# A change to a kernel

A Trainium2 kernel in raw Bass. Each change is traced through the code before it is run; then its result is given, and at the end why.

## The inputs

From the reference program:

~~~python
kernel_name = 'mk_macaron_d2_jaxref_r8_5292e3'
~~~

The reference program's inputs, by name, type and shape:

~~~text
L0_attn_x: float32 [2, 512, 512]
L0_attn_norm_w: float32 [512]
L0_attn_in_proj_w: float32 [18560, 512]
L0_attn_conv_w: float32 [10240, 4]
L0_attn_conv_b: float32 [10240]
L0_attn_dt_bias: float32 [128]
L0_attn_A_log: float32 [128]
L0_attn_Dp: float32 [128]
L0_attn_gnorm_w: float32 [8192]
L0_attn_out_proj_w: float32 [512, 8192]
L0_ffn_w1: int32 [5504, 64]
L0_ffn_s1: float32 [11008]
L0_ffn_w2: int32 [5504, 64]
L0_ffn_s2: float32 [11008]
L0_ffn_w3: int32 [5504, 64]
L0_ffn_s3: float32 [11008]
L1_attn_Wq: float32 [512, 512]
L1_attn_Wk: float32 [128, 512]
L1_attn_Wv: float32 [128, 512]
L1_attn_Wo: float32 [512, 512]
L1_ffn_Wq: float32 [64, 512]
L1_ffn_Wr: float32 [48, 64]
L1_ffn_aux_keys: float32 [128, 64]
L1_ffn_aux_values: float32 [128, 512]
L1_ffn_Wvd: float32 [32, 512]
L1_ffn_Wvu: float32 [512, 32]
L1_ffn_Wu1: float32 [128, 512]
L1_ffn_bu1: float32 [128]
L1_ffn_Wu2: float32 [1, 128]
L1_ffn_bu2: float32 [1]
L1_ffn_gate_w1: float32 []
L1_ffn_gate_bias: float32 []
L1_ffn_log_rel: float32 [128]
~~~

## The kernel

This version passes the check below. Parts that the changes do not touch are left out, as marked.

~~~python
# ... lines 1 to 3 stand in the diff
import concourse.bass as bass
from concourse import mybir
from concourse.alu_op_type import AluOpType as ALU
F32 = mybir.dt.float32
F32R = mybir.dt.float32r
I32 = mybir.dt.int32
ACT = mybir.ActivationFunctionType
AX = mybir.AxisListType
P = 128
SEQS, SEQ, D = 2, 512, 512
TOK = SEQS * SEQ
NT = TOK // P
# ... lines 16 to 19 left out
HEADS, HD, GROUPS, STATE, TAPS, CHUNK = 128, 64, 8, 128, 4, 128
# ... lines 21 to 23 left out
GT = GW // P
# ... lines 25 to 27 left out
class Chip:
# ... lines 29 to 34 left out
    def sb(self, name, shape, dtype=F32):
        return self.ctx.enter_context(self.nc.sbuf_tensor(self.prefix + name, shape, dtype))
# ... lines 37 to 43 left out
        self.hi, self.lo, self.hi_read = hi, lo, hi[:].bitcast(F32)
# ... lines 45 to 48 left out
class Chain:
    def __init__(self, eng, sem, base=0):
        self.eng, self.sem, self.base, self.n = eng, sem, base, 0
    def step(self, ins):
        ins.then_inc(self.sem, 1)
        self.n += 1
    def wait(self):
        self.eng.wait_ge(self.sem, self.base + self.n)
    def link(self, ins):
        self.step(ins)
        self.wait()
def norm_transpose(nc, g, name, dst, xn, rms_w=None, var_out=None):
    x, ps, ident, nhalf = g["x"], g["ps"], g["ident"], g["nhalf"]
    with ExitStack() as ctx:
# ... lines 63 to 66 left out
        rstd = c.sb("rstd", [P, NT])
# ... lines 68 to 165 left out
def q4_ffn(nc, g, name):
    x, ps, d = g["x"], g["ps"], g["dram"]
    with ExitStack() as ctx:
# ... lines 169 to 202 left out
        with nc.Block() as block:
            @block.sync
            def _(e):
                e.dma_start(shifts[:], d["shifts"]).then_inc(sh_in, 16)
                for u in range(NW):
# ... lines 208 to 211 left out
                    rv, sv = view(raw[:, n, :], u), view(scl[:, n, :], u)
# ... lines 213 to 328 left out
    x, ps, d, ident, ones, nhalf = g["x"], g["ps"], g["dram"], g["ident"], g["ones"], g["nhalf"]
# ... lines 330 to 547 left out
def attention(nc, g, name):
    x, ps, psum, d, ident = g["x"], g["ps"], g["psum"], g["dram"], g["ident"]
    QT = SEQ // P
    QPK = NH // NKV
    PAIRS = NH // 2
# ... lines 553 to 557 left out
    HALF = PAIRS // 2
    SCALE = AHD ** -0.5
    with ExitStack() as ctx:
# ... lines 561 to 600 left out
        with nc.Block() as block:
# ... lines 602 to 616 left out
            def _(e):
# ... lines 618 to 624 left out
                with e.Fori(0, SEQS) as b:
# ... lines 626 to 676 left out
                    def turn(m):
                        qt, u = divmod(m, PAIRS)
                        e.wait_ge(exped, b * M + m + 1 + CR)
                        e.wait_ge(pt_act, b * M + m + CR)
                        e.wait_ge(pt_dve, b * M + m + CR)
                        for h in range(2):
                            for t in range(qt + 1):
                                last = e.transpose(psum[:, 4 + h, t * P:(t + 1) * P],
                                                   pr[:, m % 2, h, t * P:(t + 1) * P], ident[:])
                        last.then_inc(turned, 1)
# ... lines 687 to 736 left out
            def _(e):
# ... lines 738 to 747 left out
                with e.Fori(0, SEQS) as b:
# ... lines 749 to 771 left out
                    for m in range(M + 7):
                        if m < M:
# ... lines 774 to 778 left out
                            for h in range(2):
                                hd = 2 * (m % PAIRS) + h
                                last = e.activation(pr[:, m % 2, h, 0:n], psum[:, 2 * (m % 2) + h, 0:n], ACT.Exp,
                                                    bias=nm[:, m % 2, h:h + 1], scale=SCALE,
# ... lines 783 to 798 left out
            def _(e):
# ... lines 800 to 807 left out
                with e.Fori(0, SEQS) as b:
# ... lines 809 to 853 left out
                    for m in range(M + 8):
# ... lines 855 to 862 left out
                        if k is not None and k % 2 == 1:
# ... lines 864 to 866 left out
                            e.tensor_tensor(xv, xv, ps[7], ALU.add).then_inc(x_done, 1)
                    assert ch.n == NC
UNITS = GROUPS * GT
HALF = SEQ // 2
WCOL = HALF + P
# ... lines 872 to 893 stand in the diff
    NRAW, NSPLIT = 4, 4
    with ExitStack() as ctx:
        c_ = Chip(nc, ctx, name)
        hT = c_.pair("hT", [P, DT, TOK])
        ts = c_.sb("ts", [P, NT, 2, HEADS])
        td = c_.sb("td", [P, SEQS * 2, HEADS])
# ... lines 900 to 915 left out
        mask = c_.sb("mask", [P, WCOL])
        cw = c_.sb("cw", [P, GROUPS, 2 + GT, TAPS + 1])
        dgn = c_.sb("dgn", [P, GROUPS, GT, 2])
        hid = c_.sb("hid", [P, 3, SEQS, SEQ])
        bc = c_.sb("bc", [P, 2, SEQS, SEQ])
        gate = c_.sb("gate", [P, 2, SEQS, SEQ])
        z = c_.sb("z", [P, GT, SEQS, SEQ])
        ssq = c_.sb("ssq", [P, SEQS, SEQ])
        zs = c_.pair("zs", [P, 2, SEQ])
        A = c_.sb("A", [P, 2, 2, SEQ])
# ... lines 926 to 958 stand in the diff
            @block.sync
            def _(e):
                def source(kind, n, *rest):
# ... lines 962 to 964 left out
                def load(k):
                    if k >= len(plan.tiles):
                        return
                    if k >= NRAW:
                        e.wait_ge(s["w_lo"], k - NRAW + 1)
                    src = source(*plan.tiles[k])
                    dst = raw[:, k % NRAW, :]
                    if len(src.shape) == 3:
                        dst = dst.rearrange("p (a n) -> p a n", a=DT)
                    e.dma_start(dst, src).then_inc(raw_in[k % NRAW], 16)
                def load_sums(m):
                    if m >= 2 * UNITS:
                        return
                    if m >= 2:
                        e.wait_ge(s["sub_a"] if m % 2 else s["sub_d"], m // 2)
                    ap = bass.AP(tensor=a_dram.tensor, offset=m // 2 * 2 * TOK + m % 2 * SEQ,
                                 ap=[[0, P], [TOK, 2], [1, SEQ]])
                    e.dma_start(A[:, m % 2], ap).then_inc(A_in[m % 2], 16)
                def load_starts(u):
# ... lines 984 to 990 stand in the diff
                        e.dma_start(Eb[HD * h:HD * h + HD, u % 2], ap).then_inc(E_in[u % 2], 16)
                load(0)
                e.dma_start(cw[:], d["conv"].rearrange("g p a k -> p g a k")).then_inc(s["cw_in"], 16)
# ... lines 994 to 1000 left out
                e.dma_start(dgn[:], d["dgn"].rearrange("g p a k -> p g a k")).then_inc(s["const_in"], 16)
                load_starts(0)
                load_starts(1)
                for k in range(4, 8):
                    load(k)
                for item in (("B", 0), ("C", 0), ("h", 0), ("h", 1)):
# ... lines 1007 to 1037 stand in the diff
                        begin(*item)
                        e.wait_ge(s["w_lo"], k + 1)
                    wh, wl = (t[:, k % NSPLIT, :].rearrange("p (a n) -> p a n", a=DT) for t in (w.hi, w.lo))
# ... lines 1041 to 1043 left out
                                       a == 0, a == DT - 1)
                    if b == 1:
                        last.then_inc(s["full"], 1)
# ... lines 1047 to 1053 stand in the diff
                        e.matmul(out[:, c, 0:HALF], bc[:, 0, b, q:q + P], bc[:, 1, b, q:q + HALF],
                                 start=True, stop=True)
                        last = e.matmul(out[:, c, HALF:WCOL], bc[:, 0, b, q + P:q + HALF],
                                        bc[:, 1, b, q + P:q + HALF], start=True, stop=True)
                    last.then_inc(s["full"], 1)
                def turn_b(grp):
                    begin("bt", grp)
                    out = banks("bt", grp)[:, 0]
                    for t in range(4):
# ... lines 1063 to 1115 stand in the diff
                    out = banks("sum", grp)[:, 0]
                    for t in range(NT):
                        b, q = divmod(t, 4)
                        last = e.matmul(out[:, t:t + 1], ssq[:, b, q * P:(q + 1) * P], ones[:, 0:1],
                                        start=True, stop=True)
                    last.then_inc(s["full"], 1)
                def out_part(grp, p, i):
                    k, q = plan.tile["o", grp, p, i], part(grp, p, i)
# ... lines 1124 to 1131 stand in the diff
                        sl = (slice(None), q % 2, slice(t * P, (t + 1) * P))
                        last = matmul3(e, ps[4 + t], zs.hi[sl], zs.lo[sl], w.hi[:, k % NSPLIT, :],
                                       w.lo[:, k % NSPLIT, :], i == 0, i == GT - 1)
                    last.then_inc(s["out_used"], 1)
# ... lines 1136 to 1181 stand in the diff
                    return hid[:, n % 3] if kind == "h" else bc[:, 0 if kind == "B" else 1]
                def taps(kind, n):
# ... lines 1184 to 1186 left out
                def split(k):
                    if k >= len(plan.tiles):
                        return
                    e.wait_ge(raw_in[k % NRAW], 16 * (k // NRAW + 1))
                    e.copy(w.hi[:, k % NSPLIT, :], raw[:, k % NRAW, :]).then_inc(s["w_hi"], 1)
# ... lines 1192 to 1198 stand in the diff
                    split(plan.tile[kind, n] + 4)
                def silu(kind, n):
# ... lines 1201 to 1206 stand in the diff
                        e.wait_ge(s["gated"], u - 1)
                        e.wait_ge(s["added"], adds(u - 2))
                    e.activation(gate[:, u % 2], banks("g", u), ACT.Silu).then_inc(free[pair_of("g", u)], 1)
                    split(plan.tile["g", u] + 4)
                def differences(m, blocks):
                    u, b = divmod(m, 2)
                    for c, h, j in blocks:
# ... lines 1214 to 1235 stand in the diff
                        e.wait_ge(*filled("sum", u // GT - 1))
                    dst = ssq[:] if u % GT == 0 else gate[:, u % 2]
                    e.activation(dst, z[:, u % GT], ACT.Square).then_inc(s["squared"], 1)
                def z_part(grp, p, i):
                    q = part(grp, p, i)
                    e.wait_ge(s["gated"], grp * GT + i + 1)
                    if q >= 2:
                        e.wait_ge(s["out_used"], q - 1)
                    e.activation(zs.hi[:, q % 2, :], z[:, i, p, :], ACT.Copy, scale=dgn[:, grp, i, 1:2]
                                 ).then_inc(s["z_hi"], 1)
                def after_part(grp, p, i):
                    e.wait_ge(s["out_used"], part(grp, p, i) + 1)
                    split(plan.tile["o", grp, p, i] + 4)
                for k in range(4):
                    split(k)
# ... lines 1251 to 1310 stand in the diff
                    if k >= len(plan.tiles):
                        return
# ... lines 1313 to 1325 stand in the diff
                    t = z[:, u % GT]
                    e.tensor_tensor(t, t, gate[:, u % 2], ALU.mult).then_inc(s["gated"], 1)
                def add_squares(u):
                    e.wait_ge(s["squared"], u + 1)
                    if u % GT == 0:
                        return
# ... lines 1332 to 1397 stand in the diff
                    e.tensor_tensor(cb[:, b], banks("cb", grp, b)[:, :, 0:WCOL],
                                    mask[:, :].unsqueeze(1).to_broadcast([P, 2, WCOL]), ALU.mult
                                    ).then_inc(free[pair_of("cb", grp, b)], 1)
                def products(m):
                    e.wait_ge(s["exped"], m + 1)
                    if m % (2 * GT) < 2:
                        e.wait_ge(*freed("cb", m // (2 * GT), m % 2))
# ... lines 1405 to 1427 stand in the diff
                    e.scalar_tensor_tensor(zs.lo[:, q % 2, :], z[:, i, p, :], dgn[:, grp, i, 1:2],
                                           zs.hi_read[:, q % 2, :], ALU.mult, ALU.subtract).then_inc(s["z_lo"], 1)
                def means(grp):
                    e.wait_ge(*filled("sum", grp))
                    e.tensor_scalar(sv[:], banks("sum", grp)[:, 0, 0:NT], 1.0 / GW, EPS, ALU.mult, ALU.add
                                    ).then_inc(free[pair_of("sum", grp)], 1)
                def outputs(grp, p):
                    e.wait_ge(s["out_used"], part(grp, p, GT - 1) + 1)
                    e.wait_ge(s["rstd_ready"], grp + 1)
                    for t in range(4):
# ... lines 1438 to 1488 stand in the diff
    w, ws = c_.sb("w", [P, DT, HEADS]), c_.pair("ws", [P, DT, HEADS])
    hp = c_.sb("hp", [P, 2])
    A = c_.sb("A", [P, 1])
# ... lines 1492 to 1494 left out
    w_in, mm, zz_ready, az_ready, ez_ready, w1_ready, ln_ready, a_ready, acs_ready, e_ready, dif, dec_ready, turned, \
        copied, stored, dve, init, w_hi, w_lo = (
# ... lines 1497 to 1500 left out
    with nc.Block() as block:
# ... lines 1502 to 1511 left out
        def _(e):
# ... lines 1513 to 1517 left out
                                   a == DT - 1)
                last.then_inc(mm, 1)
# ... lines 1520 to 1527 stand in the diff
            for t in range(2 * SEQS):
                q = t // 2 * SEQ + t % 2 * P
                last = e.transpose(psum[:, 6, t * P:(t + 1) * P], dec[:, q:q + P], ident[:])
            last.then_inc(turned, 1)
        @block.vector
        def _(e):
# ... lines 1534 to 1558 left out
            for n in range(4):
                e.wait_ge(turned, n + 1)
                src = ps[2 + n].rearrange("p (t h) -> p t h", t=4)
# ... lines 1562 to 1579 left out
def build(nc, d, out, stages):
    ctx = ExitStack()
    with ctx:
        c = Chip(nc, ctx, "s_")
        g = {"dram": d, "x": c.sb("x", [P, NT, D]), "ident": c.sb("ident", [P, P]), "ones": c.sb("ones", [P, P]),
             "nhalf": c.sb("nhalf", [P, 16]),
             "psum": ctx.enter_context(nc.psum_tensor("psum", [P, 8, 512], F32))}
# ... lines 1587 to 1609 left out
def shape_constants():
# ... lines 1611 to 1613 left out
    hi, lo = (0, 4), (28, 28)
# ... lines 1615 to 1700 left out
~~~

## The check

Each version is built for the chip and then run in the instruction-level simulator with its race detector on. The run must end, and the outputs must be finite and agree with the reference within bounds. A version can fail by a data race, a semaphore race, a deadlock, NaN or inf, wrong values, a read of memory that it has not written, or a refusal by the build. The simulator fills memory that was never written with NaN and refuses most reads of bytes that still belong to an earlier tile. The race detector takes semaphore waits and drains, with what follows from them, as order. Queue order serves between TensorE's matmuls and transposes, except in the row-tile case below; on another engine it does not order a compute instruction's write after an earlier compute instruction's read, whatever the distance. It also counts as data races, when nothing orders them, two engines on one PSUM bank and 32-partition quadrant, reads included; two matmuls from different row tiles of one tiling mode into one bank and quadrant; and two Pool instructions in which different Q7 cores both read or both write the same 16 partitions, the cores being counted from each operand's start partition. A wait on an engine's compute instruction covers its earlier compute instructions. Most reads of SBUF or PSUM bytes last written under another tensor's name are refused, padding included.

## Change 1, to the kernel above

~~~diff
--- before.py
+++ after.py
@@ -1,3 +1,4 @@
+import itertools
 import math
 from contextlib import ExitStack
 import numpy as np
@@ -872,22 +873,32 @@
 class Plan:
     def __init__(self):
         tiles = [("B", 0), ("C", 0), ("h", 0), ("h", 1), ("g", 0)]
-        uses = tiles + [("cb", 0, 0), ("cb", 0, 1), ("bt", 0)]
+        uses = tiles + [("t", 0), ("cb", 0, 0), ("cb", 0, 1), ("bt", 0)]
         for u in range(UNITS):
             new = [t for t in (("h", u + 2), ("g", u + 1)) if t[1] < UNITS]
-            tiles, uses = tiles + new, uses + new
+            tiles = tiles + new
+            uses = uses + ([("t", u + 1)] if u + 1 < UNITS else []) + new
             if u % GT == GT - 1:
                 grp = u // GT
-                more = grp + 1 < GROUPS
-                tiles = tiles + ([("B", grp + 1)] if more else []) + [("o", grp, 0, i) for i in range(GT)]
-                tiles = tiles + ([("C", grp + 1)] if more else []) + [("o", grp, 1, i) for i in range(GT)]
-                uses = uses + ([("B", grp + 1)] if more else []) + [("sum", grp)]
-                if more:
-                    uses = uses + [("C", grp + 1), ("cb", grp + 1, 0), ("cb", grp + 1, 1), ("bt", grp + 1)]
+                both = [("B", grp + 1), ("C", grp + 1)] if grp + 1 < GROUPS else []
+                tiles = tiles + both + [("o", grp, p, i) for p in range(SEQS) for i in range(GT)]
+                uses = uses + both + [("sum", grp)]
+                if both:
+                    uses = uses + [("cb", grp + 1, 0), ("cb", grp + 1, 1), ("bt", grp + 1)]
         self.tiles = tiles
         self.tile = {t: n for n, t in enumerate(tiles)}
+        self.uses = uses
         self.use = {t: n for n, t in enumerate(uses)}
         self.conv = {t: n for n, t in enumerate(t for t in tiles if t[0] in "BCh")}
+        order = [("B", 0), ("C", 0), ("h", 0)]
+        for u in range(UNITS - 1):
+            order += [("h", u + 1)] + ([("B", u // GT + 1), ("C", u // GT + 1)] if u % GT == GT - 1 else [])
+        self.active = {t: n for n, t in enumerate(order)}
+        self.frees = {}
+        count = [0, 0]
+        for n, t in enumerate(uses):
+            count[n % 2] += t[0] != "t"
+            self.frees[t] = count[n % 2]
 def mamba(nc, g, name):
     x, ps, psum, d, ident, ones, nhalf = (g[n] for n in ("x", "ps", "psum", "dram", "ident", "ones", "nhalf"))
     plan = Plan()
@@ -926,33 +937,37 @@
         L = c_.sb("L", [P, 3, 2, 2, WCOL])
         cb = c_.sb("cb", [P, SEQS, 2, WCOL])
         bt = c_.sb("bt", [P, SEQS, 2, STATE])
-        hc = c_.sb("hc", [P, 2, 4, P])
-        hcw = c_.sb("hcw", [P, 2, 2, P])
+        hc = c_.sb("hc", [P, NT, P])
+        hcw = c_.sb("hcw", [P, 2 * SEQS, P])
         Eb = c_.sb("Eb", [P, 2, SEQS, HALF])
         yo = c_.sb("yo", [P, SEQS, HALF])
-        prev = c_.sb("prev", [STATE, P])
+        prev = c_.sb("prev", [STATE, SEQS, P])
+        zero = c_.sb("zero", [P, 1])
         sv, rstd = c_.sb("sv", [P, NT]), c_.sb("rstd", [P, NT])
-        names = ("const_in", "cw_in", "full", "w_hi", "w_lo", "tapped", "active", "turned", "hc_ready", "hcw_ready", "sub_d",
-                 "sub_a", "exped", "m_ready", "state", "prev_ready", "y_done", "o_done", "combined", "gated",
-                 "squared", "added", "rstd_ready", "z_hi", "z_lo", "out_used", "out_read", "dve")
+        names = ("const_in", "cw_in", "full", "w_hi", "w_lo", "tapped", "active", "hc_ready", "hcw_ready", "sub_d",
+                 "sub_a", "exped", "m_ready", "state", "prev_ready", "y_done", "o_done", "skipped", "yo_ready",
+                 "combined", "gated", "squared", "added", "rstd_ready", "z_hi", "z_lo", "out_used", "out_read", "dve")
         s = {n: c_.sem(n) for n in names}
         free = [c_.sem(f"free{i}") for i in range(2)]
         raw_in = [c_.sem(f"raw_in{i}") for i in range(NRAW)]
         A_in = [c_.sem(f"A_in{i}") for i in range(2)]
         E_in = [c_.sem(f"E_in{i}") for i in range(2)]
-        CONST_IN = 16 * 4
+        CONST_IN = 16 * 3 + 1
         def pair_of(*item):
             return plan.use[item] % 2
         def banks(*item):
             n = 2 * pair_of(*item)
             return psum[:, n:n + 2, :]
         def freed(*item):
-            n = plan.use[item]
-            return free[n % 2], n // 2 + 1
+            if item[0] == "t":
+                return s["hc_ready"], item[1] + 1
+            return free[plan.use[item] % 2], plan.frees[item]
         def filled(*item):
             return s["full"], plan.use[item] + 1
         def adds(u):
             return u // GT * (GT - 1) + u % GT
+        def token_tile(b, c, j):
+            return 4 * c + 2 * b + j
         def part(grp, p, i):
             return (grp * 2 + p) * GT + i
         with nc.Block() as block:
@@ -984,7 +999,7 @@
                     if u >= UNITS:
                         return
                     if u >= 2:
-                        e.wait_ge(s["combined"], u - 1)
+                        e.wait_ge(s["yo_ready"], u - 1)
                     for h in range(2):
                         ap = bass.AP(tensor=e_dram.tensor, offset=(2 * u + h) * TOK + HALF,
                                      ap=[[0, HD], [SEQ, SEQS], [1, HALF]])
@@ -1007,31 +1022,31 @@
                     load(plan.tile[item] + 8)
                 load_sums(2)
                 load_sums(3)
+                load_sums(4)
                 for u in range(UNITS):
+                    grp = u // GT
+                    load_starts(u + 2)
+                    load_sums(2 * u + 5)
+                    load_sums(2 * u + 6)
                     if u % GT or u == 0:
                         load(plan.tile["g", u] + 8)
-                    load_sums(2 * u + 4)
                     if u + 2 < UNITS:
                         load(plan.tile["h", u + 2] + 8)
-                    load_sums(2 * u + 5)
-                    load_starts(u + 2)
-                    if u % GT == GT - 1:
-                        grp = u // GT
-                        if u + 1 < UNITS:
-                            load(plan.tile["g", u + 1] + 8)
-                            load(plan.tile["B", grp + 1] + 8)
+                    if u % GT < GT - 1:
+                        continue
+                    if u + 1 < UNITS:
+                        load(plan.tile["g", u + 1] + 8)
+                        load(plan.tile["B", grp + 1] + 8)
+                        load(plan.tile["C", grp + 1] + 8)
+                    for p in range(SEQS):
                         for i in range(GT):
-                            load(plan.tile["o", grp, 0, i] + 8)
-                        if u + 1 < UNITS:
-                            load(plan.tile["C", grp + 1] + 8)
-                        for i in range(GT):
-                            load(plan.tile["o", grp, 1, i] + 8)
+                            load(plan.tile["o", grp, p, i] + 8)
             @block.tensor
             def _(e):
                 def begin(*item):
                     n = plan.use[item]
                     if n >= 2:
-                        e.wait_ge(free[n % 2], n // 2)
+                        e.wait_ge(*freed(*plan.uses[n - 2]))
                 def project(item, b):
                     k = plan.tile[item]
                     if b == 0:
@@ -1047,7 +1062,7 @@
                 def inner(grp, b):
                     begin("cb", grp, b)
                     if b == 0:
-                        e.wait_ge(s["active"], plan.conv["C", grp] + 1)
+                        e.wait_ge(s["active"], plan.active["C", grp] + 1)
                     out = banks("cb", grp, b)
                     for c in range(2):
                         q = c * HALF
@@ -1063,53 +1078,56 @@
                         b, j = divmod(t, 2)
                         last = e.transpose(out[:, t * P:(t + 1) * P], bc[:, 0, b, j * P:(j + 1) * P], ident[:])
                     last.then_inc(s["full"], 1)
-                def turn(u, b):
-                    m = 2 * u + b
-                    if b == 0:
-                        e.wait_ge(s["active"], plan.conv["h", u] + 1)
-                        if u and u % GT == 0:
+                def turn(u):
+                    begin("t", u)
+                    e.wait_ge(s["active"], plan.active["h", u] + 1)
+                    out = banks("t", u)
+                    for b in range(SEQS):
+                        for n in range(4):
+                            c, j = divmod(n, 2)
+                            last = e.transpose(out[:, c, (2 * b + j) * P:(2 * b + j + 1) * P],
+                                               hid[:, u % 3, b, n * P:(n + 1) * P], ident[:])
+                    last.then_inc(s["full"], 1)
+                def states(u):
+                    e.wait_ge(s["hcw_ready"], u + 1)
+                    if u % GT == 0:
+                        e.wait_ge(*freed("bt", u // GT))
+                        if u:
                             e.wait_ge(s["out_read"], 8 * (u // GT) - 3)
-                    if m:
-                        e.wait_ge(s["prev_ready"], m)
-                    for t in range(4):
-                        last = e.transpose(psum[:, 4, t * P:(t + 1) * P], hid[:, u % 3, b, t * P:(t + 1) * P],
-                                           ident[:])
-                    last.then_inc(s["turned"], 1)
-                def state(u, b):
-                    m = 2 * u + b
-                    e.wait_ge(s["hcw_ready"], m + 1)
-                    if b == 0 and u % GT == 0:
-                        e.wait_ge(*freed("bt", u // GT))
-                    for j in range(2):
-                        last = e.matmul(psum[:, 4, 0:P], bt[:, b, j, :], hcw[:, m % 2, j, :], start=j == 0, stop=j == 1)
+                    for b in range(SEQS):
+                        for j in range(2):
+                            last = e.matmul(psum[:, 4, b * P:(b + 1) * P], bt[:, b, j, :], hcw[:, 2 * b + j, :],
+                                            start=j == 0, stop=j == 1)
                     last.then_inc(s["state"], 1)
                 def within(u, b):
                     m = 2 * u + b
                     e.wait_ge(s["m_ready"], m + 1)
                     if u:
-                        e.wait_ge(s["combined"], u)
+                        e.wait_ge(s["skipped"], u)
                     if u and u % GT == 0:
                         e.wait_ge(s["out_read"], 8 * (u // GT) - 2 + b)
                     for c in range(2):
                         q = c * HALF
                         for h in range(2):
                             lo = HD * h
-                            e.matmul(psum[lo:lo + HD, 5 + b, q:q + HALF], hc[:, m % 2, 2 * c, lo:lo + HD],
+                            e.matmul(psum[lo:lo + HD, 5 + b, q:q + HALF], hc[:, token_tile(b, c, 0), lo:lo + HD],
                                      L[:, m % 3, c, h, 0:HALF], start=True, stop=False)
                         for h in range(2):
                             lo = HD * h
-                            last = e.matmul(psum[lo:lo + HD, 5 + b, q + P:q + HALF], hc[:, m % 2, 2 * c + 1, lo:lo + HD],
+                            last = e.matmul(psum[lo:lo + HD, 5 + b, q + P:q + HALF],
+                                            hc[:, token_tile(b, c, 1), lo:lo + HD],
                                             L[:, m % 3, c, h, HALF:WCOL], start=False, stop=True)
                     last.then_inc(s["y_done"], 1)
-                def carried(u, b):
-                    m = 2 * u + b
-                    e.wait_ge(s["prev_ready"], m + 1)
+                def carried(u):
+                    e.wait_ge(s["prev_ready"], u + 1)
                     if u:
-                        e.wait_ge(s["combined"], u)
+                        e.wait_ge(s["yo_ready"], u)
                     if u and u % GT == 0:
                         e.wait_ge(s["out_read"], 8 * (u // GT))
-                    e.matmul(psum[:, 7, b * HALF:(b + 1) * HALF], prev[:], bc[:, 1, b, HALF:SEQ],
-                             start=True, stop=True).then_inc(s["o_done"], 1)
+                    for b in range(SEQS):
+                        last = e.matmul(psum[:, 7, b * HALF:(b + 1) * HALF], prev[:, b, :], bc[:, 1, b, HALF:SEQ],
+                                        start=True, stop=True)
+                    last.then_inc(s["o_done"], 1)
                 def sums(grp):
                     begin("sum", grp)
                     e.wait_ge(s["added"], adds(grp * GT + GT - 1))
@@ -1124,8 +1142,8 @@
                     e.wait_ge(s["w_lo"], k + 1)
                     e.wait_ge(s["z_lo"], q + 1)
                     if i == 0 and p == 0:
-                        e.wait_ge(s["combined"], (grp + 1) * GT)
-                        e.wait_ge(s["prev_ready"], 2 * (grp + 1) * GT)
+                        e.wait_ge(s["skipped"], (grp + 1) * GT)
+                        e.wait_ge(s["yo_ready"], (grp + 1) * GT)
                     for t in range(4):
                         if i == 0 and p == 1:
                             e.wait_ge(s["out_read"], 8 * grp + t + 1)
@@ -1136,46 +1154,39 @@
                 for item in (("B", 0), ("C", 0), ("h", 0), ("h", 1), ("g", 0)):
                     project(item, 0)
                     project(item, 1)
+                turn(0)
                 inner(0, 0)
                 inner(0, 1)
                 turn_b(0)
                 for u in range(UNITS):
                     grp = u // GT
-                    turn(u, 0)
-                    if u + 2 < UNITS:
-                        project(("h", u + 2), 0)
-                    state(u, 0)
+                    more = grp + 1 < GROUPS
+                    states(u)
                     within(u, 0)
-                    turn(u, 1)
-                    if u + 2 < UNITS:
-                        project(("h", u + 2), 1)
-                    carried(u, 0)
-                    state(u, 1)
                     within(u, 1)
+                    carried(u)
                     if u + 1 < UNITS:
-                        project(("g", u + 1), 0)
-                    carried(u, 1)
-                    if u + 1 < UNITS:
-                        project(("g", u + 1), 1)
+                        turn(u + 1)
+                    for item in (("h", u + 2), ("g", u + 1)):
+                        if item[1] < UNITS:
+                            project(item, 0)
+                            project(item, 1)
                     if u % GT < GT - 1:
                         continue
-                    if grp + 1 < GROUPS:
-                        project(("B", grp + 1), 0)
-                        project(("B", grp + 1), 1)
+                    if more:
+                        for item in (("B", grp + 1), ("C", grp + 1)):
+                            project(item, 0)
+                            project(item, 1)
                     for i in range(GT):
                         out_part(grp, 0, i)
-                        if i == 5:
+                        if i == 2:
                             sums(grp)
-                    if grp + 1 < GROUPS:
-                        project(("C", grp + 1), 0)
-                        project(("C", grp + 1), 1)
+                    if more:
+                        inner(grp + 1, 0)
+                        inner(grp + 1, 1)
+                        turn_b(grp + 1)
                     for i in range(GT):
                         out_part(grp, 1, i)
-                        if i == 5 and grp + 1 < GROUPS:
-                            inner(grp + 1, 0)
-                            inner(grp + 1, 1)
-                    if grp + 1 < GROUPS:
-                        turn_b(grp + 1)
             @block.scalar
             def _(e):
                 def target(kind, n):
@@ -1192,7 +1203,7 @@
                 def newest_tap(kind, n):
                     e.wait_ge(*filled(kind, n))
                     if kind == "h" and n >= 3:
-                        e.wait_ge(s["combined"], n - 2)
+                        e.wait_ge(s["skipped"], n - 2)
                     grp, i = taps(kind, n)
                     e.activation(target(kind, n), banks(kind, n), ACT.Identity, bias=cw[:, grp, i, TAPS:TAPS + 1],
                                  scale=cw[:, grp, i, TAPS - 1:TAPS]).then_inc(s["tapped"], 1)
@@ -1201,6 +1212,10 @@
                     e.wait_ge(*freed(kind, n))
                     t = target(kind, n)
                     e.activation(t, t, ACT.Silu).then_inc(s["active"], 1)
+                def turned_b(grp):
+                    e.wait_ge(*filled("bt", grp))
+                    e.copy(bt[:].rearrange("p b j n -> p (b j n)"), banks("bt", grp)[:, 0]
+                           ).then_inc(free[pair_of("bt", grp)], 1)
                 def gate_silu(u):
                     e.wait_ge(*filled("g", u))
                     if u >= 2:
@@ -1214,22 +1229,20 @@
                         lo, to = (0, HALF) if j == 0 else (P, HALF)
                         last = e.activation(L[:, m % 3, c, h, (0 if j == 0 else HALF):(HALF if j == 0 else WCOL)],
                                             A[:, m % 2, h, c * HALF + lo:c * HALF + to], ACT.Relu,
-                                            bias=ts[:, 4 * b + 2 * c + j, 1, 2 * u + h:2 * u + h + 1], scale=-1.0)
+                                            bias=ts[:, token_tile(b, c, j), 1, 2 * u + h:2 * u + h + 1], scale=-1.0)
                     return last
-                def first_differences(m):
+                def all_differences(m):
                     e.wait_ge(A_in[m % 2], 16 * (m // 2 + 1))
                     if m >= 3:
                         e.wait_ge(s["y_done"], m - 2)
-                    differences(m, [(0, 0, 0), (0, 0, 1), (0, 1, 0), (0, 1, 1)])
-                def last_differences(m):
-                    differences(m, [(1, 0, 0), (1, 0, 1), (1, 1, 0), (1, 1, 1)]).then_inc(s["sub_a"], 1)
+                    differences(m, itertools.product(range(2), repeat=3)).then_inc(s["sub_a"], 1)
                 def decay(m):
                     e.wait_ge(s["sub_a"] if m % 2 else s["sub_d"], m // 2 + 1)
                     t = L[:, m % 3].rearrange("p c h i -> p (c h i)")
                     e.activation(t, t, ACT.Exp, scale=-1.0 if m % 2 else 1.0).then_inc(s["exped"], 1)
-                def pass_state(m):
-                    e.wait_ge(s["state"], m + 1)
-                    e.copy(prev[:], psum[:, 4, 0:P]).then_inc(s["prev_ready"], 1)
+                def pass_states(u):
+                    e.wait_ge(s["state"], u + 1)
+                    e.copy(prev[:].rearrange("p b n -> p (b n)"), psum[:, 4, 0:SEQS * P]).then_inc(s["prev_ready"], 1)
                 def square(u):
                     e.wait_ge(s["gated"], u + 1)
                     if u % GT == 0 and u:
@@ -1251,60 +1264,50 @@
                 e.wait_ge(s["cw_in"], 16)
                 for item in (("B", 0), ("C", 0), ("h", 0), ("h", 1)):
                     newest_tap(*item)
-                first_differences(1)
-                last_differences(1)
+                for item in (("B", 0), ("C", 0), ("h", 0)):
+                    silu(*item)
+                gate_silu(0)
+                all_differences(1)
                 decay(0)
                 decay(1)
-                for item in (("B", 0), ("C", 0), ("h", 0), ("h", 1)):
-                    silu(*item)
-                gate_silu(0)
-                e.wait_ge(*filled("bt", 0))
-                e.copy(bt[:].rearrange("p b j n -> p (b j n)"), banks("bt", 0)[:, 0]).then_inc(free[pair_of("bt", 0)], 1)
+                turned_b(0)
                 for u in range(UNITS):
                     grp, i = divmod(u, GT)
+                    more = grp + 1 < GROUPS
+                    if u + 1 < UNITS:
+                        silu("h", u + 1)
+                    pass_states(u)
                     if i:
                         gate_silu(u)
-                    pass_state(2 * u)
                     if u + 1 < UNITS:
                         decay(2 * u + 2)
-                        first_differences(2 * u + 3)
-                    if i:
-                        square(u - 1)
+                        all_differences(2 * u + 3)
                     if u + 2 < UNITS:
                         newest_tap("h", u + 2)
-                    pass_state(2 * u + 1)
                     if u + 1 < UNITS:
-                        last_differences(2 * u + 3)
                         decay(2 * u + 3)
-                    if u + 2 < UNITS:
-                        silu("h", u + 2)
+                    square(u)
                     if i < GT - 1:
                         continue
-                    more = grp + 1 < GROUPS
                     if more:
                         gate_silu(u + 1)
                     z_part(grp, 0, 0)
                     z_part(grp, 0, 1)
                     if more:
                         newest_tap("B", grp + 1)
-                    square(u)
+                        newest_tap("C", grp + 1)
+                        silu("B", grp + 1)
                     for i in range(GT):
+                        z_part(grp, (i + 2) // GT, (i + 2) % GT)
                         after_part(grp, 0, i)
-                        z_part(grp, (i + 2) // GT, (i + 2) % GT)
-                        if i == 1 and more:
-                            silu("B", grp + 1)
-                    if more:
-                        newest_tap("C", grp + 1)
-                    for i in range(GT):
-                        after_part(grp, 1, i)
-                        if i + 2 < GT:
-                            z_part(grp, 1, i + 2)
                         if i == 2 and more:
                             silu("C", grp + 1)
                     if more:
-                        e.wait_ge(*filled("bt", grp + 1))
-                        e.copy(bt[:].rearrange("p b j n -> p (b j n)"), banks("bt", grp + 1)[:, 0]
-                               ).then_inc(free[pair_of("bt", grp + 1)], 1)
+                        turned_b(grp + 1)
+                    for i in range(GT):
+                        if i + 2 < GT:
+                            z_part(grp, 1, i + 2)
+                        after_part(grp, 1, i)
             @block.gpsimd
             def _(e):
                 def low(k):
@@ -1313,13 +1316,16 @@
                     e.wait_ge(s["w_hi"], k + 1)
                     e.tensor_tensor(w.lo[:, k % NSPLIT, :], raw[:, k % NRAW, :], w.hi_read[:, k % NSPLIT, :],
                                     ALU.subtract).then_inc(s["w_lo"], 1)
-                def to_end(m):
-                    u, b = divmod(m, 2)
-                    e.wait_ge(s["hc_ready"], m + 1)
-                    e.tensor_tensor(hcw[:, m % 2].rearrange("p j (h n) -> p j h n", h=2),
-                                    hc[:, m % 2, 0:2].rearrange("p j (h n) -> p j h n", h=2),
-                                    td[:, 2 * b:2 * b + 2, 2 * u:2 * u + 2].unsqueeze(3).to_broadcast([P, 2, 2, HD]),
+                def to_end(u):
+                    e.wait_ge(s["hc_ready"], u + 1)
+                    e.tensor_tensor(hcw[:].rearrange("p t (h n) -> p t h n", h=2),
+                                    hc[:, 0:2 * SEQS].rearrange("p t (h n) -> p t h n", h=2),
+                                    td[:, :, 2 * u:2 * u + 2].unsqueeze(3).to_broadcast([P, 2 * SEQS, 2, HD]),
                                     ALU.mult).then_inc(s["hcw_ready"], 1)
+                def add_carried(u):
+                    e.wait_ge(s["yo_ready"], u + 1)
+                    t = z[:, u % GT, :, HALF:]
+                    e.tensor_tensor(t, t, yo[:], ALU.add).then_inc(s["combined"], 1)
                 def gate_product(u):
                     e.wait_ge(s["combined"], u + 1)
                     e.wait_ge(*freed("g", u))
@@ -1332,66 +1338,63 @@
                     if u % GT > 1:
                         e.wait_ge(s["added"], adds(u) - 1)
                     e.tensor_tensor(ssq[:], ssq[:], gate[:, u % 2], ALU.add).then_inc(s["added"], 1)
-                e.memset(mask[:, P:HALF], 1.0).then_inc(s["const_in"], 16)
+                e.memset(mask[:, P:HALF], 1.0).then_inc(s["const_in"], 1)
                 for k in range(8):
                     low(k)
+                to_end(0)
                 for u in range(UNITS):
                     grp, i = divmod(u, GT)
+                    more = grp + 1 < GROUPS
+                    add_carried(u)
+                    if u + 1 < UNITS:
+                        to_end(u + 1)
+                    gate_product(u)
                     if i or u == 0:
                         low(plan.tile["g", u] + 4)
-                    to_end(2 * u)
-                    if i:
-                        gate_product(u - 1)
-                    to_end(2 * u + 1)
                     if u + 2 < UNITS:
                         low(plan.tile["h", u + 2] + 4)
-                    if i:
-                        add_squares(u - 1)
+                    add_squares(u)
                     if i < GT - 1:
                         continue
-                    more = grp + 1 < GROUPS
                     if more:
                         low(plan.tile["g", u + 1] + 4)
-                    gate_product(u)
-                    if more:
                         low(plan.tile["B", grp + 1] + 4)
-                    add_squares(u)
-                    for i in range(GT):
-                        low(plan.tile["o", grp, 0, i] + 4)
-                        if i == 6:
-                            e.wait_ge(*freed("sum", grp))
-                            e.tensor_tensor(rstd[:], sv[:], nhalf[:, 0:NT], ALU.pow).then_inc(s["rstd_ready"], 1)
-                    if more:
                         low(plan.tile["C", grp + 1] + 4)
-                    for i in range(GT):
-                        low(plan.tile["o", grp, 1, i] + 4)
+                    for p in range(SEQS):
+                        for i in range(GT):
+                            low(plan.tile["o", grp, p, i] + 4)
+                            if p == 0 and i == 4:
+                                e.wait_ge(*freed("sum", grp))
+                                e.tensor_tensor(rstd[:], sv[:], nhalf[:, 0:NT], ALU.pow).then_inc(s["rstd_ready"], 1)
             @block.vector
             def _(e):
                 ch = Chain(e, s["dve"])
-                def convolve(kind, n):
+                def convolve(kind, n, which=(1, 2, 3)):
                     t = hid[:, n % 3] if kind == "h" else bc[:, 0 if kind == "B" else 1]
                     grp, i = (n // GT, 2 + n % GT) if kind == "h" else (n, 0 if kind == "B" else 1)
-                    e.wait_ge(s["tapped"], plan.conv[kind, n] + 1)
-                    for k in (1, 2, 3):
+                    if 1 in which:
+                        e.wait_ge(s["tapped"], plan.conv[kind, n] + 1)
+                    for k in which:
+                        if k > 1:
+                            ch.wait()
                         ins = e.scalar_tensor_tensor(t[:, :, k:], banks(kind, n)[:, :, :SEQ - k],
                                                      cw[:, grp, i, 3 - k:4 - k], t[:, :, k:], ALU.mult, ALU.add)
                         if k < 3:
-                            ch.link(ins)
-                    ins.then_inc(free[pair_of(kind, n)], 1)
+                            ch.step(ins)
+                        else:
+                            ins.then_inc(free[pair_of(kind, n)], 1)
                 def differences(m):
                     u, b = divmod(m, 2)
                     e.wait_ge(A_in[m % 2], 16 * (m // 2 + 1))
                     if m >= 3:
                         e.wait_ge(s["y_done"], m - 2)
-                    for c in range(2):
-                        for h in range(2):
-                            q = c * HALF
-                            t = 4 * b + 2 * c
-                            head = slice(2 * u + h, 2 * u + h + 1)
-                            e.tensor_scalar(L[:, m % 3, c, h, 0:HALF], A[:, m % 2, h, q:q + HALF], ts[:, t, 1, head],
-                                            0.0, ALU.subtract, ALU.min)
-                            last = e.tensor_scalar(L[:, m % 3, c, h, HALF:], A[:, m % 2, h, q + P:q + HALF],
-                                                   ts[:, t + 1, 1, head], 0.0, ALU.subtract, ALU.min)
+                    for c, h, j in itertools.product(range(2), repeat=3):
+                        lo = c * HALF + j * P
+                        hi = (c + 1) * HALF
+                        head = slice(2 * u + h, 2 * u + h + 1)
+                        out = L[:, m % 3, c, h, HALF:WCOL] if j else L[:, m % 3, c, h, 0:HALF]
+                        last = e.scalar_tensor_tensor(out, A[:, m % 2, h, lo:hi], ts[:, token_tile(b, c, j), 1, head],
+                                                      zero[:, 0:1].to_broadcast([P, hi - lo]), ALU.subtract, ALU.min)
                     last.then_inc(s["sub_d"], 1)
                 def masked(grp, b):
                     e.wait_ge(*filled("cb", grp, b))
@@ -1405,23 +1408,24 @@
                     t = L[:, m % 3]
                     e.tensor_tensor(t, t, cb[:, m % 2].unsqueeze(2).to_broadcast([P, 2, 2, WCOL]), ALU.mult
                                     ).then_inc(s["m_ready"], 1)
-                def by_token(m):
-                    u, b = divmod(m, 2)
-                    e.wait_ge(s["turned"], m + 1)
-                    e.tensor_tensor(hc[:, m % 2].rearrange("p t (h n) -> p t h n", h=2),
-                                    ps[4].rearrange("p (t h n) -> p t h n", t=4, h=2),
-                                    ts[:, 4 * b:4 * b + 4, 0, 2 * u:2 * u + 2].unsqueeze(3).to_broadcast([P, 4, 2, HD]),
+                def by_token(u):
+                    e.wait_ge(*filled("t", u))
+                    e.tensor_tensor(hc[:].rearrange("p t (h n) -> p t h n", h=2),
+                                    banks("t", u).rearrange("p c (t h n) -> p (c t) h n", t=4, h=2),
+                                    ts[:, :, 0, 2 * u:2 * u + 2].unsqueeze(3).to_broadcast([P, NT, 2, HD]),
                                     ALU.mult).then_inc(s["hc_ready"], 1)
-                def combine(u):
+                def skip(u):
                     grp, i = divmod(u, GT)
                     e.wait_ge(s["y_done"], 2 * u + 2)
-                    ch.step(e.scalar_tensor_tensor(z[:, i], hid[:, u % 3], dgn[:, grp, i, 0:1], psum[:, 5:7, :],
-                                                   ALU.mult, ALU.add))
+                    e.scalar_tensor_tensor(z[:, i], hid[:, u % 3], dgn[:, grp, i, 0:1], psum[:, 5:7, :],
+                                           ALU.mult, ALU.add).then_inc(s["skipped"], 1)
+                def carried(u):
                     e.wait_ge(E_in[u % 2], 32 * (u // 2 + 1))
-                    e.wait_ge(s["o_done"], 2 * u + 2)
-                    ch.link(e.tensor_tensor(yo[:], ps[7].rearrange("p (b n) -> p b n", b=SEQS), Eb[:, u % 2], ALU.mult))
-                    t = z[:, i, :, HALF:]
-                    e.tensor_tensor(t, t, yo[:], ALU.add).then_inc(s["combined"], 1)
+                    e.wait_ge(s["o_done"], u + 1)
+                    if u:
+                        e.wait_ge(s["combined"], u)
+                    e.tensor_tensor(yo[:], ps[7].rearrange("p (b n) -> p b n", b=SEQS), Eb[:, u % 2], ALU.mult
+                                    ).then_inc(s["yo_ready"], 1)
                 def z_low(grp, p, i):
                     q = part(grp, p, i)
                     e.wait_ge(s["z_hi"], q + 1)
@@ -1438,51 +1442,61 @@
                         n = p * 4 + t
                         e.scalar_tensor_tensor(x[:, n, :], ps[4 + t], rstd[:, n:n + 1], x[:, n, :], ALU.mult, ALU.add
                                                ).then_inc(s["out_read"], 1)
+                ch.link(e.memset(zero[:], 0.0))
                 e.wait_ge(s["cw_in"], 16)
-                e.wait_ge(s["const_in"], CONST_IN)
                 differences(0)
                 for item in (("B", 0), ("C", 0), ("h", 0), ("h", 1)):
                     convolve(*item)
+                differences(2)
+                by_token(0)
+                e.wait_ge(s["const_in"], CONST_IN)
                 masked(0, 0)
+                products(0)
                 masked(0, 1)
-                products(0)
+                products(1)
                 for u in range(UNITS):
                     grp, i = divmod(u, GT)
-                    by_token(2 * u)
+                    more = grp + 1 < GROUPS
+                    skip(u)
+                    carried(u)
                     if u + 1 < UNITS:
-                        differences(2 * u + 2)
-                    products(2 * u + 1)
-                    by_token(2 * u + 1)
+                        by_token(u + 1)
                     if i < GT - 1:
                         products(2 * u + 2)
                     if u + 2 < UNITS:
+                        differences(2 * u + 4)
                         convolve("h", u + 2)
-                    combine(u)
                     if i < GT - 1:
+                        products(2 * u + 3)
                         continue
-                    more = grp + 1 < GROUPS
                     z_low(grp, 0, 0)
                     z_low(grp, 0, 1)
                     if more:
                         convolve("B", grp + 1)
-                    for i in range(2, 6):
+                        convolve("C", grp + 1, (1, 2))
+                    z_low(grp, 0, 2)
+                    if more:
+                        convolve("C", grp + 1, (3,))
+                    z_low(grp, 0, 3)
+                    means(grp)
+                    for i in range(4, GT):
                         z_low(grp, 0, i)
-                    means(grp)
-                    z_low(grp, 0, 6)
-                    z_low(grp, 0, 7)
                     z_low(grp, 1, 0)
                     outputs(grp, 0)
                     z_low(grp, 1, 1)
                     if more:
-                        convolve("C", grp + 1)
-                    for i in range(2, 7):
-                        z_low(grp, 1, i)
+                        masked(grp + 1, 0)
+                    z_low(grp, 1, 2)
                     if more:
-                        masked(grp + 1, 0)
-                    z_low(grp, 1, 7)
+                        products(2 * u + 2)
+                    z_low(grp, 1, 3)
                     if more:
                         masked(grp + 1, 1)
-                        products(2 * u + 2)
+                    z_low(grp, 1, 4)
+                    if more:
+                        products(2 * u + 3)
+                    for i in range(5, GT):
+                        z_low(grp, 1, i)
                     outputs(grp, 1)
 def time_steps(nc, g, c_, hT, ts, td, a_dram, e_dram):
     ps, psum, d, ident = g["ps"], g["psum"], g["dram"], g["ident"]
@@ -1520,8 +1534,9 @@
             e.wait_ge(acs_ready, NTC)
             for n, src in enumerate((dt, acs)):
                 for t in range(NT):
+                    q = t // 2 % 2 * SEQ + t // 4 * HALF + t % 2 * P
                     last = e.transpose(psum[:, 2 + 2 * n + t // 4, (t % 4) * P:(t % 4 + 1) * P],
-                                       src[:, t * P:(t + 1) * P], ident[:])
+                                       src[:, q:q + P], ident[:])
                     if t % 4 == 3:
                         last.then_inc(turned, 1)
             e.wait_ge(dec_ready, 1)
~~~

### Trace

1. Hunks in order.
- Import: `itertools`.
- `Plan`: adds "t" uses, puts B and C of the next group together, adds `uses`, `active`, `frees`.
- Buffers: `hc` [P,NT,P], `hcw` [P,4,P], `prev` [STATE,2,P], new `zero`; semaphores `skipped` and `yo_ready` in, `turned` out; `CONST_IN` 49.
- Sync: `load_starts` waits `yo_ready`; loads reordered.
- TensorE: `turn(u)` fills a bank pair; `states`, `carried` serve both sequences; `within` uses `token_tile`; the waits of `out_part` change.
- ScalarE: `turned_b`, `all_differences`, `pass_states`, new loop order.
- Pool: `to_end(u)`, `add_carried`, memset increment 1.
- VectorE: split `convolve`, `differences` with `zero`, `skip`, `carried`, new order.
- `time_steps`: permuted transposes for `ts`.

2. Do the plan's uses match TensorE's issue order? Uses: B0 0, C0 1, h0 2, h1 3, g0 4, t0 5, cb 6 and 7, bt 8; u=0 adds t1 9, h2 10, g1 11. At u=7: t8, h9, g8, B1, C1, sum0, cb, cb, bt. TensorE runs `turn(0)`, inner twice, `turn_b`, then per unit `turn(u+1)`, h, g, then B, C, `sums` inside the first out parts, inner, inner, `turn_b`. At u=62 only t63 and g63; at u=63 no projection, only the sum. The orders agree, so `full` counts match.

3. Can a `free` count be met by the wrong increment? `begin` waits `e.wait_ge(*freed(*plan.uses[n - 2]))`; a "t" adds nothing to `frees` and maps to `hc_ready` u+1. Each use of a pair starts after the previous one was freed, so increments within a pair are ordered whichever engine makes them.

4. Does `active` count correctly? ScalarE: B0, C0, h0, then h(u+1) at the head of each unit; at u=7 h8, then B1, C1. The list `order` is the same. `tapped` follows tile order h9, B1, C1, as does `newest_tap`.

5. Token order. `token_tile` is 4c+2b+j; `turn` writes bank c, column block 2b+j, from hid block n=2c+j. The transposes of `time_steps` take q = b·SEQ + c·HALF + j·P at the same t. `hc[:, 0:4]` is c=0, indexed 2b+j, which is the order of `td` (q = t//2·SEQ + t%2·P). `states` reads `hcw[:, 2 * b + j]`. The values agree. The lines that write `ts` are partly left out; the printed `src` keeps four tiles a bank.

6. Single buffering of `hc` and `hcw`: can `by_token(u+1)` overwrite `hc` while `within(u)` or `to_end(u)` reads it? It waits for `full` of t(u+1), issued after `within(u)` and after `states(u)`, which waited `hcw_ready` u+1. `to_end(u+1)` waits that `by_token`, hence after `states(u)`. Ordered.

7. `prev` and bank 4. `pass_states(u)` waits `state` u+1, which follows `carried(u-1)`, the reader of `prev`. `states(u)` overwrites bank 4 after `carried(u-1)` waited `prev_ready` u. Its two groups use columns 0–127 and 128–255, one finished before the other's start flag clears the bank's bits, so nothing accumulated is lost (the Trainium skill's PSUM page says a start clears bits, not data). At group starts `out_read` 8g−3, 8g−2+b and 8g cover banks 4, 5+b and 7.

8. Banks 5 to 7 in `out_part`: `skipped` and `yo_ready` reach (grp+1)·GT, the two readers. `within(u)` waits `skipped` u, `carried(u)` waits `yo_ready` u.

9. `yo` and `z`. VectorE `carried(u)` waits `combined` u before rewriting `yo`. `add_carried` waits only `yo_ready`; is `z` from `skip(u)` covered? `skip` is an earlier VectorE instruction, so that wait covers it. At u=8 `skip` overwrites z[0], which `z_low` read on VectorE: `y_done` 18 follows `within`'s wait on `out_read`, incremented after those reads.

10. L slots. `differences(2u+4)` takes slot (2u+1)%3 and waits `y_done` 2u+2; `all_differences(2u+3)` takes slot 2u%3 and waits `y_done` 2u+1. Both follow the old reader. A: `load_sums(m)` waits `sub_d` or `sub_a` at m//2, the last user m−2. Sync u issues 2u+5 and 2u+6, needed in unit u+1.

11. `hid`: `newest_tap("h", n)` waits `skipped` n−2, that is `skip(n-3)`; `turn(n-3)` precedes `full` of h(n).

12. `zero`: written by `ch.link(e.memset(zero[:], 0.0))`, waited before `differences(0)`. Lengths: j=0 gives 256, j=1 128 = WCOL−HALF. All inputs start at partition 0, so the same-quadrant rule of the Trainium skill's VectorE page holds. `convolve("C", grp + 1, (3,))` begins with `ch.wait()`, after k=2.

13. `const_in`: the old 64 with a memset of 16 left three DMAs; 48+1 = 49. VectorE now waits it before `masked(0, 0)`, with `dgn` first used in `skip`, later.

14. Prologue deadlock? `turn(0)` needs h1 freed and `active` 3; ScalarE's silus wait only for convolves. cb(0,0) needs `gate_silu(0)`, before `turned_b(0)`. cb(0,1) needs `hc_ready` 1, from `by_token(0)`. bt needs `masked(0,0)`. `differences(2)` needs `load_sums(2)`, behind load 11, which needs `w_lo` 8; Pool runs eight lows before `to_end(0)`, and splits 4–7 come with the first taps. It moves.

15. Middle trip, u=3. `turn(4)` waits h4 freed (unit 2) and `silu("h", 4)` at ScalarE's head. h5 waits g3 freed, `gate_silu(3)` after `pass_states(3)`. g4 waits `hc_ready` 5. Pool: `add_carried(3)`, `to_end(4)`, `gate_product(3)`; ScalarE's `square(3)` comes last. No cycle.

16. Group end, u=7. C1 needs g8 freed: `gate_silu(8)` precedes `newest_tap("C")`. The weight lows go in tile order: C1 by g7+4, o0 by h9+4, o1 by g8+4, o2 by B1+4, o3 by C1+4. `silu("B")` needs VectorE's convolve after two `z_low`, whose `z_part` is issued. `z_part` q=2 waits `out_used` 1, which needs `z_lo` 1. `sums` after part 2 needs `z_lo` 3 and B1 freed; `means` follows `z_low` 3. `silu("C")` at i=2 needs tap 3, after `z_low` 2.

17. Then cb(1,0) needs C1 freed and active, cb(1,1) needs `means`, bt needs `masked(1,0)`. VectorE reaches that after `z_low(0,1,1)`, q=9, which ScalarE issues at i=7 before `turned_b(1)`. `rstd_ready` needs low(o4+4), split at `after_part(0,4)`. `z_low(0,1,2)` needs `out_used` 9, after `turn_b`. `products(16)` and `products(17)` need `exped` from ScalarE's u=7. This closes too.

18. Operands and space. `by_token` reads two contiguous banks merged as (c t), with one PSUM input; Pool touches SBUF only. Growth is about 0.5 KiB per partition; the total cannot be formed.

19. No fault survives. The riskiest new access is `by_token(u+1)` rewriting the single `hc`; `e.wait_ge(*filled("t", u))` closes it, behind `within(u)` and `states(u)`. The forecast is a pass, with leftover risk in unseen lines and space.

Verdict before the run: it passes the check (chance of passing: 87 in 100).

### Result

The version passed the check. It also gave the right result on a Trainium2 chip.

## Why change 1 passed

A near version deadlocked:

~~~text
DeadlockException: Deadlock detected!
simulate(): machine quiescent with 53 timeline(s) still parked — deadlock:
  core 0 I-11931: parked on SemWait { wait: SyncWait { sync_type: semaphore, id: 106, ant_name: Some("mamba1_full"), wait_mode: sem_ge_imm, wait_value: Some(39), wait_reg: None }, receive_overhead_ns: 8 }
  core 0 I-14588: parked on SemWait { wait: SyncWait { sync_type: semaphore, id: 107, ant_name: Some("mamba1_w_hi"), wait_mode: sem_ge_imm, wait_value: Some(36), wait_reg: None }, receive_overhead_ns: 35 }
[cut]
~~~

From that version to this one:

~~~diff
--- before.py
+++ after.py
@@ -891,4 +891,8 @@
         self.use = {t: n for n, t in enumerate(uses)}
         self.conv = {t: n for n, t in enumerate(t for t in tiles if t[0] in "BCh")}
+        order = [("B", 0), ("C", 0), ("h", 0)]
+        for u in range(UNITS - 1):
+            order += [("h", u + 1)] + ([("B", u // GT + 1), ("C", u // GT + 1)] if u % GT == GT - 1 else [])
+        self.active = {t: n for n, t in enumerate(order)}
         self.frees = {}
         count = [0, 0]
@@ -1059,5 +1063,5 @@
                     begin("cb", grp, b)
                     if b == 0:
-                        e.wait_ge(s["active"], plan.conv["C", grp] + 1)
+                        e.wait_ge(s["active"], plan.active["C", grp] + 1)
                     out = banks("cb", grp, b)
                     for c in range(2):
@@ -1077,5 +1081,5 @@
                 def turn(u):
                     begin("t", u)
-                    e.wait_ge(s["active"], plan.conv["h", u] + 1)
+                    e.wait_ge(s["active"], plan.active["h", u] + 1)
                     out = banks("t", u)
                     for b in range(SEQS):
~~~

The easiest place to break is the count behind `active`. ScalarE fires it in silu order, which this change makes different from tile order: `silu("h", u + 1)` opens each unit, while C1 is activated inside unit 7's tail. In `order`, C1 has index 12 and h9 index 13. In `plan.conv`, h9 is 11, B1 12 and C1 13.

The near version made `inner(1, 0)` wait for `active` 14. Only 13 silus come before `turned_b(1)` on ScalarE, and the fourteenth, h9, stands behind it. `turned_b(1)` waits for `full` from `turn_b(1)`, which TensorE issues after `inner(1, 0)`: a cycle.

The message fits: bt(1) is use 38, so its wait is `mamba1_full` 39. `mamba1_w_hi` 36 is Pool's `low(35)`, whose `split(35)` follows in `after_part(0, 1, 0)`, behind `turned_b(1)`. TensorE's own parked wait is in the cut part, so that link is likely rather than printed.

`plan.active["C", grp] + 1` gives 13, which `silu("C", 1)` supplies. By tile order `turn(9)` would also have waited for only 12, before h9's silu (not run). The rule comes from the code: a threshold must count increments in the order the incrementing engine issues them.

The trace in hindsight. The forecast was right. Step 4 decided it: it matched `order` with ScalarE's silus and `tapped` with tile order, which is exactly where the near version broke. Steps 16 and 17 followed the group boundary where that version stuck. Recounted: uses, pair waits, `out_read` thresholds, L slots and tile numbers; Step 5 rested partly on left-out lines for the writer of `ts`, and step 13 for two of the three DMAs behind 49. The result settles both, together with the space total left open in step 18, and the chip run gave the right result as well.

To carry over. When a change reorders instructions that increment one semaphore, recount each wait's threshold in the incrementing engine's new order, especially at group boundaries, and check that the last increment needed does not stand behind something the waiter feeds.
